# A change to a kernel

A Trainium2 kernel in raw Bass. Each change is traced through the code before it is run; then its result is given, and at the end why.

## The inputs

The reference program's inputs, by name, type and shape:

~~~text
x: float32 [1250, 1024]
src: int32 [41250]
dst: int32 [41250]
edge_weight: float32 [41250]
L0_gnn_bias: float32 [1024]
L0_mix_W_qkv: float32 [1024, 3072]
L0_mix_qn_w: float32 [1024]
L0_mix_kn_w: float32 [1024]
L0_mix_W_out: float32 [1024, 1024]
L0_mix_b_out: float32 [1024]
L0_ffn_norm_scale: float32 [1024]
L0_ffn_gate_w: float32 [1024, 8]
L0_ffn_gate_b: float32 [8]
L0_ffn_mlp1_w: float32 [8, 1024, 512]
L0_ffn_mlp1_b: float32 [8, 512]
L0_ffn_mlp2_w: float32 [8, 256, 1024]
L0_ffn_mlp2_b: float32 [8, 1024]
~~~

## The kernel

This version passes the check below. Parts that the changes do not touch are left out, as marked.

~~~python
from contextlib import ExitStack
import concourse.bass as bass
from concourse import mybir
F32 = mybir.dt.float32
F16 = mybir.dt.float16
I32 = mybir.dt.int32
U32 = mybir.dt.uint32
ALU = mybir.AluOpType
ACT = mybir.ActivationFunctionType
AX = mybir.AxisListType
ENG = mybir.EngineType
P = 128
N, D = 1250, 1024
TT = 125
NT = N // TT
KT = D // P
HEADS = 16
PAIRS = HEADS // 2
AT_UNITS = PAIRS * NT // 2
E, HID = 8, 256
# ... lines 21 to 29 left out
STEPS = (GROUPS + 2) * G
# ... lines 31 to 37 left out
PIECES = 32
EARLY = 2 * NT + 2
HALF = PIECE // 2
QUARTER = PIECE // 4
QUARTERS = 4 * (PIECES - EARLY)
assert QUARTERS == 4 * NT
BLOCKS = (2 * N + E * (P - 1)) // P
SX = 32.0
SW = 256.0
ST = 16.0
# ... lines 48 to 56 left out
TOP = 212800
def build_gps_layer(nc, x, edges, gnn_bias, w_qkv, qn_w, kn_w, w_flat, b_out,
# ... lines 59 to 63 left out
    with ExitStack() as ctx:
        arena = ctx.enter_context(nc.sbuf_tensor("arena", [P, TOP // 4], F32))
        bank = [ctx.enter_context(nc.psum_tensor(f"bank{b}", [P, 512], F32)) for b in range(6)]
        windows = ctx.enter_context(nc.psum_tensor("windows", [P, G * P], F32))
        bank += [windows[:, 0:512], windows[:, 512:1024]]
        sem = lambda name: ctx.enter_context(nc.semaphore(name))
# ... lines 70 to 95 left out
        S = Place(S_AT, TOP)
        ident = S([P])
# ... lines 98 to 106 left out
        key16 = S([STEPS], F16); lo16 = S([STEPS], F16); whi16 = S([STEPS], F16); wlo = S([STEPS], F16)
        slot_at = S([STEPS], I32); base_at = S([GROUPS + 2], I32)
        one_hot_at = S.at
        one_hot = [S([3, G * P], F16) for _ in range(2)]
# ... lines 111 to 114 left out
        wq_first = S([2, KT, P], F16)
        xt = view(XNT_AT, [2, KT, N], F16)
        wkv = view(A_AT, [2, KT, 2048], F16)
        ut = view(A_AT, [KT, N])
        ut16 = view(A_AT, [KT, 2 * NT // 2, AW], F16)
        tail = Place(A_AT + 40000, A_AT + 65536)
        t_hl = [view(tail.at + h * 4 * D, [2, D], F16) for h in range(2)]
        kvn = tail([PAIRS, P])
        kvt = tail([2, PAIRS * P], F16)
# ... lines 124 to 126 left out
        wq = [wq_first, tail([2, KT, P], F16)]
        acc_lo_part = [tail([8 * P], F16) for _ in range(6)]
# ... lines 129 to 132 left out
        quarter_part = [tail([2, QUARTER], F16)]
        w_acc = view(C_AT, [WINDOWS * P])
        C = Place(C_AT, S_AT)
# ... lines 136 to 150 left out
        part = [B([2, HALF], F16) for _ in range(2)]
# ... lines 152 to 154 left out
        kt_ = [B([D], F16) for _ in range(2)]
        vt_ = [B([PAIRS, 130], F16) for _ in range(2)]
        junk = B([512], F16)
        xs = [B([D]) for _ in range(2)] + xs_late
        B.at = B_AT + 2 * PIECE * 4
        acc_lo_part += [B([8 * P], F16) for _ in range(2)]
        wo = view(B_AT, [2, KT, D], F16)
        acc_hi_part = view(table_at, [WINDOWS // 8, 8 * P], F16)
        T = Place(table_at, TOP)
# ... lines 164 to 170 stand in the diff
        after_quarter = T.at
# ... lines 172 to 177 stand in the diff
        wg = view(C_AT, [2, KT, D], F16)
        slot_off = [B_AT, XNT_AT, A_AT + 40000]
        eslot = [(view(o, [2, KT * 512], F16), view(o + 16384, [2, 2 * D], F16)) for o in slot_off]
        arena16 = arena[:, :].bitcast(F16)
        C = Place(C_AT, S_AT)
        bias = C([3 * BIAS])
        T = C
        hb = T([2 * HID]); glu = T([HID]); lin = T([HID]); sg = T([HID]); act = T([HID])
        actT = T([2, 2, P], F16)
        blk_i = T([BLOCKS], I32); bias_i = T([BLOCKS], I32); exp_i = T([BLOCKS], I32); base_i = T([E + 1], I32)
        T2 = Place(table_at, TOP)
        rows = [T2([2 * D], F16) for _ in range(2)]
        row_idx = [T2([1], I32) for _ in range(2)]
        rowT = [T2([2 * KT, P], F16) for _ in range(2)]
# ... lines 192 to 194 left out
        oh = [R([NT, E]) for _ in range(2)]
        both = R([NT, E]); rank = R([NT, E]); tot = R([NT, E]); pre = R([NT, E])
        cnt = R([E]); cnt_i = R([E], I32); nblk = R([E]); cum = R([E + 1])
        ge = R([BLOCKS, E - 1]); moved = R([BLOCKS, E - 1]); moves = R([2, E - 1])
        e_iota = R([NT, E]); b_iota = R([BLOCKS]); expf = R([BLOCKS]); expf2 = R([BLOCKS]); offf = R([2, BLOCKS])
# ... lines 200 to 203 left out
        place_hot = R([2 * NT, P], F16); block_token = R([2 * NT, BLOCKS], F16); block_hot = R([2 * NT, BLOCKS])
        R2 = Place(A_AT, A_AT + 40000)
        block_p = R2([2, 2 * NT, BLOCKS], F16); p_hl = R2([2, 2 * NT], F16)
        prob = R([2, NT]); pe_ = R([NT]); pden = R([NT]); idx_f = R([NT, E])
# ... lines 208 to 225 left out
        qk_ready = sem("qk_ready"); q_sq = sem("q_sq"); m_mm = sem("m_mm"); m_hi = sem("m_hi"); m_done = sem("m_done")
# ... lines 227 to 230 left out
        acc_hi = sem("acc_hi"); acc_lo = sem("acc_lo")
        acc_out = sem("acc_out")
        wg_in = [sem(f"wg_in{h}") for h in range(2)]; wo_in = [sem(f"wo_in{h}") for h in range(2)]; mixc_in = sem("mixc_in"); mixc_ready = sem("mixc_ready")
        xm_in = [sem(f"xm_in{h}") for h in range(2)]
        xb_ready = sem("xb_ready"); mix_mm = sem("mix_mm"); x1_half = sem("x1_half")
        xn2_ready = sem("xn2_ready"); base_ready = sem("base_ready")
        base_out = [sem(f"base_out{h}") for h in range(2)]
# ... lines 238 to 244 stand in the diff
        slots_ready = sem("slots_ready"); token_mm = sem("token_mm"); tokens_ready = sem("tokens_ready")
        w_slot_in = sem("w_slot_in"); expert_ready = sem("expert_ready")
        row_in = [sem(f"row_in{h}") for h in range(2)]; idx_ready = sem("idx_ready")
        turn_in = [sem(f"turn_in{h}") for h in range(2)]
        h_mm = sem("h_mm"); h_evac = sem("h_evac"); glu_ready = sem("glu_ready"); sg_ready = sem("sg_ready")
        act_ready = sem("act_ready"); at_psum = sem("at_psum"); a_hi = sem("a_hi"); a_done = sem("a_done")
        y_mm = sem("y_mm"); y_ready = sem("y_ready")
# ... lines 252 to 260 left out
            def done(self, ins):
                self.n += 1
                ins.then_inc(self.s, 1)
                self.eng.wait_ge(self.s, self.base + self.n)
# ... lines 265 to 271 left out
        def apart(eng):
            eng.sem_inc(passed, 1)
        def tok(i, n=TT):
            return bass.ds(i * TT, n)
# ... lines 276 to 300 left out
        def splits(unit):
# ... lines 302 to 312 left out
        def quarters(i, a=0, b=None):
            n = QUARTERS_OF[i]
            return range(first_quarter[i] + a, first_quarter[i] + (n if b is None else min(b, n)))
# ... lines 316 to 322 left out
        def _(sp):
# ... lines 324 to 403 left out
            sp.dma_start(bias_b, gnn_bias.partition_broadcast(P)).then_inc(mixc_in, 16)
            sp.dma_start(tm[1], b_out.partition_broadcast(P)).then_inc(mixc_in, 16)
            sp.wait_ge(q_mm, 21)
            sp.dma_start(scale_b, norm_scale.partition_broadcast(P)).then_inc(mixc_in, 16)
            sp.dma_start(gate_f, gate_w).then_inc(mixc_in, 16)
            sp.dma_start(gate_bias, gate_b.partition_broadcast(P)).then_inc(mixc_in, 16)
# ... lines 410 to 417 left out
            sp.wait_ge(eps_mm, 3)
            sp.dma_start(out[N:N + P, :], x[0:P, :]).then_inc(spare_in, 16)
            def quarter_rows(ref, q):
                return ref[EARLY + q // 4, :, q % 4 * QUARTER:(q % 4 + 1) * QUARTER]
            def quarter_ask(q):
                sp.dma_start(quarter[q % 2], quarter_rows(w_flat, q)).then_inc(quarter_in[q % 2], 16)
# ... lines 424 to 433 stand in the diff
                h = i % 2
                sp.wait_ge(t_lo, i + 1)
                tile_dma(sp, t_rows[i], t_hl[h].rearrange("p a b -> p (a b)"), t_out[h])
                sp.wait_ge(base_ready, i + 1)
                tile_dma(sp, base_rows[i], xm[h], base_out[h])
            def load_mixed(i):
# ... lines 440 to 444 left out
            for i in range(2, NT):
                store_mixed(i - 1)
                next_quarters(quarters(i, 0, 1))
                if i + 1 < NT:
                    load_mixed(i + 1)
                next_quarters(quarters(i, 1))
# ... lines 451 to 464 left out
            for h in range(2):
                sp.wait_ge(quarter_out[h], 16 * QUARTERS)
# ... lines 467 to 475 left out
            for e in range(3, E):
# ... lines 477 to 484 left out
        def _(pool):
# ... lines 486 to 488 left out
            st.done(pool.memset(ident, 0.0))
            pool.affine_select(out=ident, in_=ident, pattern=[[-1, P]], compare_op=ALU.not_equal, fill=1.0,
# ... lines 491 to 500 left out
            for tile_, v in ((eps_x, EPS_LN / (SX * SX)), (eps_k, EPS_Q * 65536.0), (eps_den, 64e-12 * EPS_Q),
                             (eps_b, EPS_LN), (eps_t, EPS_T / (ST * ST))):
# ... lines 503 to 508 left out
            pool.memset(qss, 0.0).then_inc(kv_zero, 1)
            st.done(pool.memset(head_mask, 0.0))
            for a in (0, 64):
                pool.memset(head_mask[a:a + 64, a:a + 64], 1.0).then_inc(kv_zero, 1)
            def attend_lo(j, g, unit):
                pool.wait_ge(at_hi, unit + 1)
                pool.tensor_tensor(ut16[:, j, bass.ds(2 * g + 1, 1), :].rearrange("p o n -> p (o n)"), att[j % 2],
                                   ut16[:, j, bass.ds(2 * g, 1), :].rearrange("p o n -> p (o n)"), ALU.subtract).then_inc(at_done, 1)
            for j in range(PAIRS):
                attend_lo(j, 0, j)
            pool.wait_ge(mixc_in, 80)
            pool.tensor_tensor(bias_b, bias_b, tm[1], ALU.add).then_inc(mixc_ready, 1)
            pool.wait_ge(mixc_ready, 1)
            def mix_in(i, h, t):
                pool.wait_ge(xm_in[h], 32 * (t + 1))
                pool.tensor_tensor(xm[h][0:TT], xm[h][0:TT], bias_b[0:TT], ALU.add).then_inc(xb_ready, 1)
            def mix_out(i, h):
                pool.wait_ge(t_ready, i + 1)
                pool.tensor_tensor(xm[h][0:TT], xm[h][0:TT], xn2[0:TT], ALU.add).then_inc(base_ready, 1)
            mix_in(0, 0, 0)
            for j in range(4):
                attend_lo(j, 1, PAIRS + j)
            mix_in(1, 1, 0)
            for j in (4, 5):
                attend_lo(j, 1, PAIRS + j)
            mix_out(0, 0)
            for j in (6, 7):
                attend_lo(j, 1, PAIRS + j)
            mix_in(2, 0, 1)
            for t in range(1, NT // 2 - 1):
                for h in range(2):
                    i = 2 * t + h
                    attend_lo(4 * h, t + 1, PAIRS * (t + 1) + 4 * h)
                    mix_out(i - 1, 1 - h)
                    for j in range(4 * h + 1, 4 * h + 4):
                        attend_lo(j, t + 1, PAIRS * (t + 1) + j)
# ... lines 545 to 550 left out
            for tile_, pattern, mult in ((e_iota, [[0, NT], [1, E]], 0), (b_iota, [[1, BLOCKS]], 0),
# ... lines 552 to 554 left out
            for e in range(E - 1):
# ... lines 556 to 559 left out
            def gather(b, s):
                pool.tensor_copy(row_idx[s], tok_of[:, bass.ds(b, 1)]).then_inc(idx_ready, 1)
                pool.wait_ge(idx_ready, b + 1)
                apart(pool)
                pool.indirect_dma_start(out=rows[s], out_offset=None, in_=t_dram,
                                        in_offset=bass.IndirectOffsetOnAxis(ap=row_idx[s], axis=0)).then_inc(row_in[s], 16)
            def add_block(b, s):
                pool.tensor_copy(to_idx[s], to_of[:, bass.ds(b, 1)]).then_inc(to_ready, 1)
                pool.wait_ge(to_ready, b + 1)
                pool.wait_ge(y_scaled, b + 1)
                if not (isinstance(b, int) and b == 0):
                    pool.wait_ge(y_added, 16 * b)
                apart(pool)
                pool.indirect_dma_start(out=out, out_offset=bass.IndirectOffsetOnAxis(ap=to_idx[s], axis=0), in_=ysb[s], in_offset=None,
                                        compute_op=ALU.add).then_inc(y_added, 16)
# ... lines 575 to 591 left out
        def _(pe):
# ... lines 593 to 596 left out
            def first_counts():
                pe.wait_ge(table_step, 1)
                for r in range(3):
                    for q in range(r):
                        pe.matmul(bank[7][:, r:r + 1], ones[0:rows_of[q], :], n_win[0:rows_of[q], q:q + 1], start=(q == 0), stop=False)
                    mm = pe.matmul(bank[7][:, r:r + 1], upper[0:rows_of[r], :], n_win[0:rows_of[r], r:r + 1], start=(r == 0), stop=True)
                mm.then_inc(table_mm, 1)
            def table_column(c, b):
                for r in range(3):
                    n = rows_of[r]
                    lhs, rhs = (ones[0:n, :], win_pick) if c == 3 else ((key_c, lo_c, ew)[c][0:n, r, :], pick)
                    mm = pe.matmul(bank[b][:, 0:STEPS], lhs, rhs[0:n, r, :], start=(r == 0), stop=(r == 2))
                mm.then_inc(table_mm, 1)
            def xt_half(i, half):
                o = bank[xt_bank(i, half)]
                for k in range(4):
                    mm = pe.transpose(o[:, k * TT:(k + 1) * TT], xs[i % 4][0:TT, (4 * half + k) * P:(4 * half + k + 1) * P], ident[0:TT, 0:TT])
                mm.then_inc(xt_psum, 1)
            def kv_unit(i, b, c0):
                for k in range(KT):
                    for n, (l, r) in enumerate(((0, 0), (0, 1), (1, 0))):
                        mm = pe.matmul(bank[b][0:TT, :], xt[:, l, k, tok(i)], wkv[:, r, k, c0:c0 + 512],
                                       start=(k == 0 and n == 0), stop=(k == KT - 1 and n == 2))
                mm.then_inc(kv_mm, 1)
            def kv_sums():
                for p in range(PAIRS):
                    for l, r in ((0, 0), (0, 1), (1, 0)):
                        mm = pe.matmul(bank[3 + p // 3][:, (p % 3) * 130:(p % 3) * 130 + 129], kt_[l][0:TT, p * P:(p + 1) * P],
                                       vt_[r][0:TT, p, 0:129], start=False, stop=False, skip_group_check=True)
                mm.then_inc(kv_used, 1)
# ... lines 627 to 631 left out
            def steps(n, zero_with=None, slot=None):
# ... lines 633 to 642 left out
                for j in range(G):
# ... lines 644 to 646 left out
                    mm = pe.matmul(o, key_lo, lo, start=False, stop=False, skip_group_check=True)
                mm.then_inc(step_mm, 1)
# ... lines 649 to 711 left out
            def kv_turn():
                pe.wait_ge(kvn_ready, 1)
                for p in range(PAIRS):
                    mm = pe.transpose(bank[3 + p // 4][:, (p % 4) * P:(p % 4 + 1) * P], kvn[:, p, :], ident)
                mm.then_inc(kvt_psum, 1)
            def wo_fold(n):
# ... lines 718 to 724 left out
                for c, (l, r) in enumerate(((0, 0), (0, 1), (1, 0))):
                    mm = pe.matmul(bank[fold_bank(n)][:, :], kvt[:, l, k * P:(k + 1) * P], wo[:, r, k, half * 512:half * 512 + 512], start=(c == 0), stop=(c == 2))
                mm.then_inc(m_mm, 1)
# ... lines 728 to 730 left out
            def attend_unit(j, g, unit, early=False):
                if early:
                    pe.wait_ge(eps_ready, 1)
                if unit >= 2:
                    pe.wait_ge(at_f, START + unit - 1)
                pe.matmul(bank[unit_bank(unit)][:, 0:AW], head_mask, ut[:, j, g * AW:(g + 1) * AW], start=True, stop=True).then_inc(at_mm, 1)
            any_x = xt[:, 0, 0, 0:512]
            def q_units(t, first=False, last=False):
                for u in range(6):
# ... lines 740 to 743 left out
                    pe.wait_ge(q_evac, START + 6 * t + (max(u - 2, 0) if isinstance(t, int) and t == 0 else u - 2))
                    for k in range(KT):
# ... lines 746 to 749 left out
                        for c, (l, r) in enumerate(((0, 0), (1, 0), (0, 1))):
                            mm = pe.matmul(bank[u % 3][:, 0:n], wq[h][:, l, k, :], xt[:, r, k, a:a + n],
                                           start=(k == 0 and c == 0), stop=(k == KT - 1 and c == 2))
                    mm.then_inc(q_mm, 1)
# ... lines 754 to 760 left out
                    if last:
# ... lines 762 to 765 left out
                        if u >= 4:
                            attend_unit(2 * u - 7, 0, 2 * u - 7, early=True)
# ... lines 768 to 776 left out
            def attend_part(t, h, o, half, a, b):
                c0 = half * 512
                for k in range(a, b):
                    for c, (l, r) in enumerate(((0, 0), (0, 1), (1, 0))):
                        mm = pe.matmul(o[half][0:TT, :], ut16[:, k, bass.ds(2 * t + l, 1), h * TT:(h + 1) * TT].rearrange("p o n -> p (o n)"),
                                       wo[:, r, k, c0:c0 + 512], start=False, stop=(k == KT - 1 and c == 2))
                if b == KT:
                    mm.then_inc(mix_mm, 1)
# ... lines 785 to 796 left out
            for j in range(4, PAIRS + 4):
                attend_unit(j % PAIRS, j // PAIRS, j)
# ... lines 799 to 801 left out
            pe.wait_ge(at_done, START + PAIRS)
            for i, half in ((0, 0), (0, 1), (1, 0), (1, 1)):
                attend_unit(4 + 2 * i + half, 1, PAIRS + 4 + 2 * i + half)
                attend_part(0, i, (bank[0:2], bank[6:8])[i], half, 0, 8)
            def mix_tile(i, h, t, attend=True):
                for half in range(2):
                    pe.wait_ge(x1_half, 2 * i - 1 + half)
                    if attend:
                        attend_unit(4 * h + half, t + 1, PAIRS * (t + 1) + 4 * h + half)
                    graph_part(i, bank[0:2], half, 0, KT)
                if h == 0:
                    pe.wait_ge(at_done, START + PAIRS * (t + 1))
                for half in range(2):
                    if attend:
# ... lines 816 to 842 stand in the diff
            pe.matmul(bank[1][:, 0:NT * E], ones[0:TT, :], both[0:TT].rearrange("p a b -> p (a b)"), start=True, stop=True).then_inc(route_mm, 1)
            pe.wait_ge(slots_ready, 1)
            for u in range(2 * NT):
                mm = pe.matmul(bank[4][:, 0:BLOCKS], place_hot[0:TT, u, :], block_token[0:TT, u, :], start=(u == 0), stop=(u == 2 * NT - 1))
            mm.then_inc(token_mm, 1)
            pe.wait_ge(probs_ready, 1)
            for u in range(2 * NT):
                for c in range(2):
                    mm = pe.matmul(bank[1][:, 0:BLOCKS], place_hot[0:TT, u, :], block_p[0:TT, c, u, :], start=(u == 0 and c == 0), stop=(u == 2 * NT - 1 and c == 1))
            mm.then_inc(prob_mm, 1)
            def up(b, s, q, off, half):
# ... lines 854 to 856 left out
                for k in range(4 * half, 4 * half + 4):
                    for c, (l, r) in enumerate(((0, 0), (0, 1), (1, 0))):
                        mm = pe.matmul(bank[6][:, :], rowT[s][:, l * KT + k, :], arena16[:, bass.ds(off + (r * KT + k) * 512, 512)],
                                       start=(k == 0 and c == 0), stop=(k == KT - 1 and c == 2))
                if half == 1:
                    mm.then_inc(h_mm, 1)
            def act_T(b):
                pe.wait_ge(act_ready, b + 1)
                for k in range(2):
                    mm = pe.transpose(bank[7][:, k * P:(k + 1) * P], act[:, k * P:(k + 1) * P], ident)
                mm.then_inc(at_psum, 1)
            def down(b):
                off = pe.value_load(blk_i[0:1, bass.ds(b, 1)], min_val=0, max_val=TOP // 2 - 12288)
                pe.wait_ge(a_done, b + 1)
                pe.wait_ge(y_ready, START + b)
                for half in range(2):
                    for k in range(2):
                        for c, (l, r) in enumerate(((0, 0), (0, 1), (1, 0))):
                            mm = pe.matmul(bank[half][:, :], actT[:, l, k, :], arena16[:, bass.ds(off + 8192 + r * 2048 + k * D + half * 512, 512)],
                                           start=(k == 0 and c == 0), stop=(k == 1 and c == 2))
                mm.then_inc(y_mm, 1)
            def expert_block(b, s, q, first=False):
                off = pe.value_load(blk_i[0:1, bass.ds(b, 1)], min_val=0, max_val=TOP // 2 - 12288)
                need = pe.value_load(exp_i[0:1, bass.ds(b, 1)], min_val=0, max_val=E)
# ... lines 881 to 897 left out
        def _(act_e):
# ... lines 899 to 904 left out
            def xt_hi_half(i, half):
                a_.wait_ge(xt_psum, 2 * i + half + 1)
                a_.activation(xt[:, 0, 4 * half:4 * half + 4, tok(i)], bank[xt_bank(i, half)][:, 0:4 * TT].rearrange("p (k n) -> p k n", n=TT), ACT.Copy).then_inc(xt_hi, 1)
            def first_sqrt():
                a_.wait_ge(stat_ready, 1)
                a_.activation(ln_sd[0:TT, 0, :], ln_mv[0:TT, 0, 1:2], ACT.Sqrt, bias=eps_x[0:TT], scale=1.0 / (SX * SX)).then_inc(sd_ready, 1)
            def row_sums(i):
                b, st_ = i % 4, row_st[0:TT, i % 2, :]
                a_.wait_ge(x_in[b], 32 * (i // 4 + 1))
                a_.activation(xs[b][0:TT], xs[b][0:TT], ACT.Copy, accum_out=st_[:, 0:1]).then_inc(row_sum, 1)
                a_.wait_ge(row_sum, i)
                a_.activation(st_[:, 1:2], st_[:, 0:1], ACT.Copy, scale=-1.0 / D).then_inc(row_mean, 1)
# ... lines 917 to 922 left out
            def row_root(i):
                st_ = row_st[0:TT, i % 2, :]
                a_.wait_ge(row_var, i)
                a_.activation(st_[:, 5:6], st_[:, 4:5], ACT.Sqrt, bias=eps_x[0:TT], scale=1.0 / (D * SX * SX)).then_inc(row_sd, 1)
            def row_norm(i):
                b, st_ = i % 4, row_st[0:TT, i % 2, :]
                a_.wait_ge(row_rs, i)
                a_.activation(xs[b][0:TT], xs[b][0:TT], ACT.Identity, bias=st_[:, 7:8], scale=st_[:, 6:7]).then_inc(xn_ready, 1)
            def wkv_part_hi(m):
                a_.wait_ge(wide_in[m % 4], 16 * (m // 4 + 1))
                a_.activation(wkv_part(0, m), wide_part(m), ACT.Copy, scale=SW).then_inc(wkv_hi, 1)
            def piece_hi(n):
# ... lines 935 to 939 left out
                a_.activation(part[n % 2][:, 0, :], stage[n % 2], ACT.Copy, scale=SW).then_inc(part_hi, 1)
# ... lines 941 to 947 left out
            def v_half(i, c):
                a_.wait_ge(kv_mm, 4 * i + 3 + c)
                a_.activation(vt_[0][0:TT, 4 * c:4 * c + 4, 0:P], bank[2 - c][0:TT, :].rearrange("p (a b) -> p a b", b=P),
                              ACT.Copy, scale=tiny[0:TT, 4:5]).then_inc(v_hi, 1)
            def k_root(i):
                a_.wait_ge(k_ss, i + 1)
                a_.activation(tiny[0:TT, 3:4], tiny[0:TT, 2:3], ACT.Sqrt, bias=eps_k[0:TT], scale=2.0 ** -20).then_inc(k_sd, 1)
# ... lines 955 to 981 left out
            def zero_sums(k):
                a_.activation(w_acc[:, k * D:(k + 1) * D].rearrange("p (a b) -> p a b", b=P), zeros.unsqueeze(1).to_broadcast([P, KT, P]), ACT.Copy).then_inc(acc_zero, 1)
            def zero_windows(n):
                if n < KV_GROUPS:
                    a_.wait_ge(acc_done, START + n)
                    a_.activation(windows[:, :].rearrange("p (a b) -> p a b", b=P), zeros.unsqueeze(1).to_broadcast([P, G, P]), ACT.Copy).then_inc(win_zero, 1)
# ... lines 988 to 1045 left out
            def kvt_copy():
                a_.wait_ge(kvt_psum, 1)
                for b in range(2):
                    a_.activation(kvt[:, 0, 4 * b * P:4 * (b + 1) * P], bank[3 + b][:, :], ACT.Copy).then_inc(kvt_hi, 1)
            def fold_hi(n):
                k, half = divmod(n, 2)
                a_.wait_ge(m_mm, n + 1)
                a_.activation(wo[:, 0, k, half * 512:half * 512 + 512], bank[fold_bank(n)][:, :], ACT.Copy, scale=FOLD).then_inc(m_hi, 1)
            a_.wait_ge(qk_ready, 1)
            def acc_part_hi(k):
                a_.activation(acc_hi_part[:, k, :], w_acc[:, k * D:(k + 1) * D], ACT.Copy).then_inc(acc_hi, 1)
            def eps_part(g):
# ... lines 1058 to 1060 left out
                a_.activation(eps_row[:, GRP[g][0]:sum(GRP[g])], bank[SQUARES[g]][:, 0:GRP[g][1]], ACT.Sqrt, bias=eps_den, scale=64e-12 / D).then_inc(eps_ready, 1)
            def attend_hi(j, g, unit):
                a_.wait_ge(at_f, START + unit + 1)
                a_.activation(ut16[:, j, 2 * g, :], att[j % 2], ACT.Copy).then_inc(at_hi, 1)
            def q_turn(t, first=False, last=False):
                for u in range(6):
                    h, g = divmod(u, 3)
                    a, n = GRP[g]
                    if last and u >= 4:
                        attend_hi(2 * u - 8, 0, 2 * u - 8)
                    a_.wait_ge(q_mm, 6 * t + u + 1)
                    a_.wait_ge(q_split, START + max(6 * t + u - 1, 0))
                    a_.activation(usq[u % 2][:, 0:n], bank[u % 3][:, 0:n], ACT.Square, scale=1.0 / (SX * SW)).then_inc(q_sq, 1)
                    a_.activation(ut[:, 2 * t + h, a:a + n], bank[u % 3][:, 0:n], ACT.Relu, scale=ks_sum[:, 2 * t + h:2 * t + h + 1]).then_inc(q_evac, 1)
                    if first and u == 3:
                        kvt_copy()
                    if last:
# ... lines 1078 to 1081 left out
                        if u >= 4:
                            attend_hi(2 * u - 7, 0, 2 * u - 7)
# ... lines 1084 to 1088 left out
            q_turn(1)
            q_turn(2)
            q_turn(3, last=True)
            for g in (1, 2):
                eps_part(g)
            def mix_sqrt(i, h):
                a_.wait_ge(stat2_ready, 2 * i + 1)
# ... lines 1096 to 1106 stand in the diff
                a_.wait_ge(t_out[h], 32 * (i // 2))
                a_.activation(t_hl[h][0:TT, 0, :], tm[h][0:TT], ACT.Copy).then_inc(t_hi, 1)
            def quarter_split(q):
                a_.wait_ge(quarter_in[q % 2], 16 * (q // 2 + 1))
                if q >= 2:
                    a_.wait_ge(quarter_out[q % 2], 32 * (q // 2))
                a_.activation(quarter_part[q % 2][:, 0, :], quarter[q % 2], ACT.Copy, scale=SW).then_inc(quarter_hi, 1)
            for j in range(4, PAIRS):
                attend_hi(j, 0, j)
# ... lines 1116 to 1149 stand in the diff
                a_.wait_ge(row_in[s], 16 * (q + 1))
                if not first:
                    a_.wait_ge(h_mm, b - 1)
                apart(a_)
                a_.dma_start_transpose(rowT[s], rows[s]).then_inc(turn_in[s], 16)
            def act_hi(b):
                a_.wait_ge(at_psum, b + 1)
                a_.wait_ge(y_mm, b)
                a_.activation(actT[:, 0, :, :], bank[7][:, 0:2 * P].rearrange("p (k n) -> p k n", n=P), ACT.Copy).then_inc(a_hi, 1)
            def sigmoid(b):
                a_.wait_ge(glu_ready, b + 1)
                a_.wait_ge(act_ready, b)
                a_.activation(sg, glu, ACT.Sigmoid, scale=1.702).then_inc(sg_ready, 1)
            def scale_y(b, s):
                a_.wait_ge(y_ready, START + b + 1)
                a_.activation(ysb[s], ysb[s], ACT.Copy, scale=p_of[:, bass.ds(b, 1)]).then_inc(y_scaled, 1)
# ... lines 1166 to 1185 left out
        def _(v):
# ... lines 1187 to 1191 left out
            def window_counts():
# ... lines 1193 to 1199 left out
                st.done(v.scalar_tensor_tensor(flat(key_c), flat(key_c), float(D // P), flat(hi_f), ALU.mult, ALU.add))
                st.done(v.tensor_tensor(flat(key_c), flat(key_c), flat(big), ALU.add))
# ... lines 1202 to 1205 left out
                st.done(v.tensor_scalar(w_prev, prev_w, float(WINDOWS - 1), 1.0, ALU.min, ALU.add))
# ... lines 1207 to 1209 left out
                v.scalar_tensor_tensor(n_win, w_last, 1.0, w_first, ALU.add, ALU.subtract).then_inc(table_step, 1)
# ... lines 1211 to 1220 left out
            def read_windows():
                v.wait_ge(table_mm, 3)
                v.tensor_copy(win_f, bank[7][:, 0:STEPS])
                v.tensor_scalar(wsc, bank[6][:, 0:STEPS], SW, None, ALU.mult).then_inc(table_read, 1)
# ... lines 1225 to 1237 left out
            def first_norm():
# ... lines 1239 to 1245 left out
                v.tensor_scalar(xs[0][0:TT], xs[0][0:TT], ln_mv[0:TT, 0, 0:1], ln_rs[0:TT, 0, :], ALU.subtract, ALU.mult).then_inc(xn_first, 1)
            def row_variance(i):
                st_ = row_st[0:TT, i % 2, :]
                v.wait_ge(row_sq, 2 * i)
                v.tensor_tensor(st_[:, 4:5], st_[:, 2:3], st_[:, 3:4], ALU.add).then_inc(row_var, 1)
# ... lines 1251 to 1255 left out
            def xt_lo_half(i, half):
                v.wait_ge(xt_hi, 2 * i + half + 1)
                v.tensor_tensor(xt[:, 1, 4 * half:4 * half + 4, tok(i)], bank[xt_bank(i, half)][:, 0:4 * TT].rearrange("p (k n) -> p k n", n=TT),
                                xt[:, 0, 4 * half:4 * half + 4, tok(i)], ALU.subtract).then_inc(xt_done, 1)
            def wkv_part_lo(m):
                v.wait_ge(wkv_hi, m + 1)
                v.scalar_tensor_tensor(wkv_part(1, m), wide_part(m), SW, wkv_part(0, m), ALU.mult, ALU.subtract).then_inc(wkv_lo, 1)
# ... lines 1263 to 1274 left out
            def accumulate(n):
# ... lines 1276 to 1281 left out
                v.tensor_tensor(w_acc[:, bass.ds(at[0], G * P)], windows[:, :], w_acc[:, bass.ds(at[0], G * P)], ALU.add).then_inc(acc_done, 1)
# ... lines 1283 to 1286 left out
            def piece_lo(n):
                h = n % 2
                v.wait_ge(part_hi, n + 1)
                v.scalar_tensor_tensor(part[h][:, 1, :], stage[h], SW, part[h][:, 0, :], ALU.mult, ALU.subtract).then_inc(piece_done, 1)
            def k_weighted(i, c):
# ... lines 1292 to 1294 left out
                v.scalar_tensor_tensor(kw[0:TT], bank[c][0:TT, :], 1.0 / SW, knw[0:TT, c * 512:(c + 1) * 512], ALU.mult, ALU.mult).then_inc(kw_ready, 1)
            def k_low(i, c):
                v.wait_ge(k_hi, 2 * i + c + 1)
                v.scalar_tensor_tensor(kt_[1][0:TT, c * 512:(c + 1) * 512], kw[0:TT], 0.0, kt_[0][0:TT, c * 512:(c + 1) * 512], ALU.max, ALU.subtract).then_inc(k_lo, 1)
            def v_half(i, c):
                v.wait_ge(v_hi, 2 * i + c + 1)
                v.scalar_tensor_tensor(vt_[1][0:TT, 4 * c:4 * c + 4, 0:P], bank[2 - c][0:TT, :].rearrange("p (a b) -> p a b", b=P),
                                       tiny[0:TT, 4:5], vt_[0][0:TT, 4 * c:4 * c + 4, 0:P], ALU.mult, ALU.subtract).then_inc(v_lo, 1)
            def k_sum():
                v.tensor_tensor(tiny[0:TT, 2:3], tiny[0:TT, 0:1], tiny[0:TT, 1:2], ALU.add).then_inc(k_ss, 1)
            def norm_of_k(i):
# ... lines 1306 to 1309 left out
                v.scalar_tensor_tensor(vt_[1][0:TT, :, P], ones[0:TT, 0:PAIRS], tiny[0:TT, 5:6], vt_[0][0:TT, :, P], ALU.mult, ALU.subtract).then_inc(k_rs, 1)
# ... lines 1311 to 1392 left out
            v.tensor_scalar(qnw, qnw, 1.0 / SW, None, ALU.mult).then_inc(qn_ready, 1)
# ... lines 1394 to 1417 left out
            def fold_lo(n):
# ... lines 1419 to 1421 left out
                v.scalar_tensor_tensor(wo[:, 1, k, c], bank[fold_bank(n)][:, :], FOLD, wo[:, 0, k, c], ALU.mult, ALU.subtract).then_inc(m_done, 1)
            def acc_part_lo(k):
                v.wait_ge(acc_hi, k + 1)
                v.tensor_tensor(acc_lo_part[k], w_acc[:, k * D:(k + 1) * D], acc_hi_part[:, k, :], ALU.subtract).then_inc(acc_lo, 1)
            def q_unit(t, u):
# ... lines 1427 to 1430 left out
                v.tensor_tensor(qss[:, g, 0:n], qss[:, g, 0:n], usq[u % 2][:, 0:n], ALU.add).then_inc(q_split, 1)
            def attend_unit(j, g, unit):
                o, a = bank[unit_bank(unit)], att[j % 2]
                cols = slice(g * AW, (g + 1) * AW)
                if unit == 0:
                    v.wait_ge(eps_ready, 1)
                v.wait_ge(at_mm, unit + 1)
                if unit >= 2:
                    v.wait_ge(at_done, START + unit - 1)
                st.done(v.tensor_tensor(a, o[:, 0:AW], eps_row[:, cols], ALU.add))
                st.done(v.reciprocal(a, a))
                v.scalar_tensor_tensor(a, ut[:, j, cols], SQ, a, ALU.mult, ALU.mult).then_inc(at_f, 1)
            def q_turn(t, first=False, last=False):
                for u in range(6):
# ... lines 1445 to 1447 left out
                    if last and u >= 4:
                        attend_unit(2 * u - 8, 0, 2 * u - 8)
# ... lines 1450 to 1454 left out
                    if last:
                        for f in folds(u):
                            fold_lo(f)
                        if u >= 4:
                            attend_unit(2 * u - 7, 0, 2 * u - 7)
# ... lines 1460 to 1465 left out
            for j in range(4, PAIRS):
                attend_unit(j, 0, j)
            def add_half(i, h, half):
                c = slice(half * 512, half * 512 + 512)
                o = bank[6 + half] if i == 1 else bank[half]
                v.wait_ge(xb_ready, i + 1)
                v.wait_ge(mix_mm, 2 * i + half + 1)
                v.scalar_tensor_tensor(xm[h][0:TT, c], o[0:TT, :], 1.0 / (SX * SW), xm[h][0:TT, c], ALU.mult, ALU.add).then_inc(x1_half, 1)
            def mix_norm(i, t, h):
                v.wait_ge(x1_half, 2 * i + 2)
                v.bn_stats(ln_st[0:TT, h, 0:6], xm[h][0:TT, 0:512])
                st.done(v.bn_stats(ln_st[0:TT, h, 6:12], xm[h][0:TT, 512:1024]))
                apart(v)
                v.bn_aggr(ln_mv[0:TT, h, :], ln_st[0:TT, h, :]).then_inc(stat2_ready, 1)
                v.wait_ge(sd2_ready, 2 * i + 1)
                st.done(v.reciprocal(ln_rs[0:TT, h, :], ln_sd[0:TT, h, :]))
                v.tensor_scalar(tiny[0:TT, 0:1], ln_mv[0:TT, h, 1:2], ln_rs[0:TT, h, :], ln_rs[0:TT, h, :], ALU.mult, ALU.mult).then_inc(stat2_ready, 1)
                v.wait_ge(base_ready, i)
# ... lines 1484 to 1490 stand in the diff
                v.wait_ge(t_hi, i + 1)
# ... lines 1492 to 1498 stand in the diff
                v.scalar_tensor_tensor(quarter_part[q % 2][:, 1, :], quarter[q % 2], SW, quarter_part[q % 2][:, 0, :], ALU.mult, ALU.subtract).then_inc(quarter_lo, 1)
            for j in range(2):
                attend_unit(j, 1, PAIRS + j)
            for half in range(2):
                attend_unit(2 + half, 1, PAIRS + 2 + half)
            for half in range(2):
                attend_unit(4 + half, 1, PAIRS + 4 + half)
                add_half(0, 0, half)
            mix_norm(0, 0, 0)
            for half in range(2):
# ... lines 1509 to 1551 stand in the diff
            v.wait_ge(route_iota, 5 + 2 * (E - 1))
            for i in range(NT):
                ins = v.max(top_v[0:TT, i, :], logits[0:TT, i, :])
            st.done(ins)
            for i in range(NT):
                ins = v.max_index(top_i[0:TT, i, :], top_v[0:TT, i, :], logits[0:TT, i, :])
            st.done(ins)
            v.tensor_tensor(pe_[0:TT], top_v[0:TT, :, 1], top_v[0:TT, :, 0], ALU.subtract).then_inc(route_exp, 1)
            st.done(v.tensor_copy(flat(idx_f[0:TT]), flat(top_i[0:TT])))
            for c in range(2):
                ins = v.tensor_tensor(oh[c][0:TT], e_iota[0:TT], idx_f[0:TT, :, c:c + 1].to_broadcast([TT, NT, E]), ALU.is_equal)
            st.done(ins)
            v.tensor_tensor(flat(both[0:TT]), flat(oh[0][0:TT]), flat(oh[1][0:TT]), ALU.add).then_inc(route_mm, 1)
            v.wait_ge(route_mm, 2)
            v.memset(pre[:, 0, :], 0.0)
            st.done(v.tensor_copy(flat(tot), bank[1][:, 0:NT * E]))
            for i in range(1, NT):
                st.done(v.tensor_tensor(pre[:, i, :], pre[:, i - 1, :], tot[:, i - 1, :], ALU.add))
            st.done(v.tensor_tensor(cnt, pre[:, NT - 1, :], tot[:, NT - 1, :], ALU.add))
            st.done(v.tensor_scalar(cnt_i, cnt, float(P - 1), None, ALU.add))
# ... lines 1572 to 1574 left out
            for e in range(E):
                st.done(v.tensor_tensor(cum[:, e + 1:e + 2], cum[:, e:e + 1], nblk[:, e:e + 1], ALU.add))
# ... lines 1577 to 1579 left out
            st.done(v.tensor_tensor(ge, b_iota.unsqueeze(2).to_broadcast([P, BLOCKS, E - 1]),
                                    cum[:, 1:E].unsqueeze(1).to_broadcast([P, BLOCKS, E - 1]), ALU.is_ge))
            st.done(v.tensor_reduce(expf, ge, AX.X, ALU.add))
            for c, to in enumerate((blk_i, bias_i)):
                st.done(v.tensor_tensor(moved, ge, moves[:, c:c + 1, :].to_broadcast([P, BLOCKS, E - 1]), ALU.mult))
                st.done(v.tensor_reduce(expf2, moved, AX.X, ALU.add))
                v.tensor_tensor(to, expf2, offf[:, c, :], ALU.add)
            st.done(v.tensor_copy(exp_i, expf))
            v.sem_inc(count_in, 1)
            st.done(v.tensor_tensor(flat(rank[0:TT]), bank[0][0:TT, 0:NT * E], flat(pre[0:TT]), ALU.add))
            st.done(v.scalar_tensor_tensor(rank[0:TT], cum[0:TT, 0:E].unsqueeze(1).to_broadcast([TT, NT, E]), float(P), rank[0:TT], ALU.mult, ALU.add))
            for c in range(2):
                st.done(v.tensor_tensor(flat(oh[c][0:TT]), flat(oh[c][0:TT]), flat(rank[0:TT]), ALU.mult))
                ins = v.tensor_reduce(slot_f[0:TT, c * NT:(c + 1) * NT], oh[c][0:TT], AX.X, ALU.add)
# ... lines 1594 to 1607 left out
            v.tensor_scalar(tok_of, bank[4][:, 0:BLOCKS], -1.0, 0.0, ALU.add, ALU.max).then_inc(tokens_ready, 1)
# ... lines 1609 to 1623 left out
            def swiglu(b):
                at = v.value_load(bias_i[0:1, bass.ds(b, 1)], min_val=0, max_val=2 * BIAS)
                v.wait_ge(h_mm, b + 1)
                v.scalar_tensor_tensor(hb, bank[6][:, :], 1.0 / (ST * SW), bias[:, bass.ds(at, 2 * HID)], ALU.mult, ALU.add).then_inc(h_evac, 1)
# ... lines 1628 to 1635 left out
            def act_lo(b):
                v.wait_ge(a_hi, b + 1)
                v.tensor_tensor(actT[:, 1, :, :], bank[7][:, 0:2 * P].rearrange("p (k n) -> p k n", n=P), actT[:, 0, :, :], ALU.subtract).then_inc(a_done, 1)
# ... lines 1639 to 1702 left out
~~~

## The check

Each version is built for the chip and then run in the instruction-level simulator with its race detector on. The run must end, and the outputs must be finite and agree with the reference within bounds. A version can fail by a data race, a semaphore race, a deadlock, NaN or inf, wrong values, a read of memory that it has not written, or a refusal by the build. The simulator fills memory that was never written with NaN and refuses most reads of bytes that still belong to an earlier tile.

## Change 1, to the kernel above

~~~diff
--- before.py
+++ after.py
@@ -164,7 +164,7 @@
         xm = [T([D]) for _ in range(2)]
         tm = [T([D]) for _ in range(2)]
         xn2 = T([D])
-        tt = T([KT, TT])
+        tt = T([2 * KT, P], F16)
         logits = T([NT, E]); top_v = T([NT, E]); top_i = T([NT, E], U32)
         quarter.append(T([QUARTER]))
         quarter_part.append(T([2, QUARTER], F16))
@@ -172,6 +172,7 @@
         bias_b = T([D]); scale_b = T([D])
         gate_f = T([KT * E])
         gate_bias = T([E])
+        gate16 = T([KT, 2 * E], F16); low_logits = T([E])
         Q = Place(stage_at, after_quarter)
         usq = [Q([GW]) for _ in range(2)]
         qss = Q([3, GW])
@@ -238,7 +239,7 @@
         sd2_ready = sem("sd2_ready"); stat2_ready = sem("stat2_ready")
         t_ready = sem("t_ready"); t_hi = sem("t_hi"); t_lo = sem("t_lo")
         t_out = [sem(f"t_out{h}") for h in range(2)]
-        tt_psum = sem("tt_psum"); tt_done = sem("tt_done")
+        tt_in = sem("tt_in"); gate_hi = sem("gate_hi"); gate_lo = sem("gate_lo")
         gate_mm = sem("gate_mm"); gate_done = sem("gate_done")
         route_iota = sem("route_iota"); route_mm = sem("route_mm")
         count_in = sem("count_in"); route_exp = sem("route_exp"); pexp_in = sem("pexp_in")
@@ -424,10 +425,10 @@
             def next_quarters(qs):
                 for q in qs:
                     sp.wait_ge(quarter_lo, q + 1)
+                    if q + 2 < QUARTERS:
+                        quarter_ask(q + 2)
                     for hl in range(2):
                         sp.dma_start(quarter_rows(split_dram[hl], q), quarter_part[q % 2][:, hl, :]).then_inc(quarter_out[q % 2], 16)
-                    if q + 2 < QUARTERS:
-                        quarter_ask(q + 2)
             for q in range(2):
                 quarter_ask(q)
             def store_mixed(i):
@@ -816,27 +817,19 @@
                         j = 4 * h + 2 + half
                         attend_unit(j, t + 1, PAIRS * (t + 1) + j)
                     attend_part(t, h, bank[0:2], half, 0, KT)
-            def gate_tile(i, h):
-                pe.wait_ge(t_ready, i + 1)
-                if not (isinstance(i, int) and i == 0):
-                    pe.wait_ge(tt_done, 2 * i)
-                for k in range(KT):
-                    mm = pe.transpose(bank[4 + k // 4][:, (k % 4) * TT:(k % 4 + 1) * TT], tm[h][0:TT, k * P:(k + 1) * P], ident[0:TT, 0:TT])
-                mm.then_inc(tt_psum, 1)
             def gate_logits(i):
-                pe.wait_ge(tt_done, 2 * (i + 1))
+                pe.wait_ge(tt_in, 16 * (i + 1))
                 pe.wait_ge(gate_done, START + i)
                 for k in range(KT):
-                    mm = pe.matmul(bank[6][0:TT, 0:E], tt[:, k, :], gate_f[:, k * E:(k + 1) * E], start=(k == 0), stop=(k == KT - 1))
+                    pe.matmul(bank[6][0:TT, 0:2 * E], tt[:, k, 0:TT], gate16[:, k, :], start=(k == 0), stop=False)
+                for k in range(KT):
+                    mm = pe.matmul(bank[6][0:TT, 0:E], tt[:, KT + k, 0:TT], gate16[:, k, 0:E], start=False, stop=(k == KT - 1))
                 mm.then_inc(gate_mm, 1)
-            gate_tile(0, 0)
-            pe.wait_ge(mixc_in, 80)
+            pe.wait_ge(gate_lo, 1)
             for i in range(2, NT):
                 mix_tile(i, i % 2, i // 2, attend=i < NT - 2)
                 gate_logits(i - 2)
-                gate_tile(i - 1, 1 - i % 2)
             gate_logits(NT - 2)
-            gate_tile(NT - 1, 1)
             gate_logits(NT - 1)
             pe.wait_ge(route_mm, 1)
             pe.matmul(bank[0][0:TT, 0:NT * E], upper[0:TT, 0:TT], both[0:TT].rearrange("p a b -> p (a b)"), start=True, stop=True)
@@ -1096,11 +1089,11 @@
                 a_.activation(ln_sd[0:TT, h, :], ln_mv[0:TT, h, 1:2], ACT.Sqrt, bias=eps_b[0:TT]).then_inc(sd2_ready, 1)
                 a_.wait_ge(stat2_ready, 2 * i + 2)
                 a_.activation(tiny[0:TT, 1:2], tiny[0:TT, 0:1], ACT.Sqrt, bias=eps_t[0:TT], scale=1.0 / (ST * ST)).then_inc(sd2_ready, 1)
-            def tt_copy(i):
-                a_.wait_ge(tt_psum, i + 1)
+            def gate_turn(i):
+                a_.wait_ge(t_lo, i + 1)
                 a_.wait_ge(gate_mm, START + i)
-                for b in range(2):
-                    a_.activation(tt[:, 4 * b:4 * b + 4, :], bank[4 + b][:, 0:4 * TT].rearrange("p (k n) -> p k n", n=TT), ACT.Copy).then_inc(tt_done, 1)
+                apart(a_)
+                a_.dma_start_transpose(tt, t_hl[i % 2].rearrange("p a b -> p (a b)")).then_inc(tt_in, 16)
             def split_hi(i):
                 h = i % 2
                 a_.wait_ge(t_ready, i + 1)
@@ -1116,34 +1109,36 @@
             for j in range(6):
                 attend_hi(j, 1, PAIRS + j)
             mix_sqrt(0, 0)
+            a_.wait_ge(mixc_in, 80)
+            a_.activation(gate16[:, :, 0:E], gate_f.rearrange("p (k e) -> p k e", e=E), ACT.Copy, scale=SW).then_inc(gate_hi, 1)
             for j in range(6, PAIRS):
                 attend_hi(j, 1, PAIRS + j)
             split_hi(0)
-            tt_copy(0)
-            for i in range(2, NT - 2):
+            for i in range(2, NT):
                 t, h = divmod(i, 2)
+                unit = PAIRS * (t + 1) + 4 * h
+                attend = i < NT - 2
                 qs = list(quarters(i))
-                attend_hi(4 * h, t + 1, PAIRS * (t + 1) + 4 * h)
                 mix_sqrt(i - 1, 1 - h)
-                for j in range(1, 4):
-                    quarter_split(qs[j - 1])
-                    if j == 1:
-                        split_hi(i - 1)
-                    attend_hi(4 * h + j, t + 1, PAIRS * (t + 1) + 4 * h + j)
-                for q in qs[3:]:
+                gate_turn(i - 2)
+                split_hi(i - 1)
+                if attend:
+                    attend_hi(4 * h, t + 1, unit)
+                    attend_hi(4 * h + 1, t + 1, unit + 1)
+                for q in qs[0:2]:
                     quarter_split(q)
-                tt_copy(i - 1)
-            for i in range(NT - 2, NT):
-                mix_sqrt(i - 1, 1 - i % 2)
-                for q in quarters(i, 0, 1):
+                if attend:
+                    attend_hi(4 * h + 2, t + 1, unit + 2)
+                for q in qs[2:4]:
                     quarter_split(q)
-                split_hi(i - 1)
-                for q in quarters(i, 1):
+                if attend:
+                    attend_hi(4 * h + 3, t + 1, unit + 3)
+                for q in qs[4:]:
                     quarter_split(q)
-                tt_copy(i - 1)
             mix_sqrt(NT - 1, 1)
+            gate_turn(NT - 2)
             split_hi(NT - 1)
-            tt_copy(NT - 1)
+            gate_turn(NT - 1)
             a_.wait_ge(route_exp, 1)
             a_.activation(pe_[0:TT], pe_[0:TT], ACT.Exp).then_inc(pexp_in, 1)
             def turn(b, s, q, first=False):
@@ -1484,7 +1479,7 @@
                 v.tensor_scalar(xn2[0:TT], xm[h][0:TT], ln_mv[0:TT, h, 0:1], ln_rs[0:TT, h, :], ALU.subtract, ALU.mult).then_inc(xn2_ready, 1)
                 v.wait_ge(sd2_ready, 2 * i + 2)
                 st.done(v.reciprocal(tiny[0:TT, 2:3], tiny[0:TT, 1:2]))
-                v.wait_ge(tt_psum, max(i - 1, 0))
+                v.wait_ge(t_lo, max(i - 1, 0))
                 v.wait_ge(xn2_ready, i + 1)
                 v.scalar_tensor_tensor(tm[h][0:TT], xn2[0:TT], tiny[0:TT, 2:3], scale_b[0:TT], ALU.mult, ALU.mult).then_inc(t_ready, 1)
             def split_lo(i):
@@ -1492,7 +1487,8 @@
                 v.tensor_tensor(t_hl[i % 2][0:TT, 1, :], tm[i % 2][0:TT], t_hl[i % 2][0:TT, 0, :], ALU.subtract).then_inc(t_lo, 1)
             def gate(i):
                 v.wait_ge(gate_mm, START + i + 1)
-                v.scalar_tensor_tensor(logits[0:TT, bass.ds(i, 1), :].rearrange("p a b -> p (a b)"), bank[6][0:TT, 0:E], 1.0 / ST, gate_bias[0:TT],
+                st.done(v.scalar_tensor_tensor(low_logits[0:TT], bank[6][0:TT, E:2 * E], 1.0 / (ST * SW), gate_bias[0:TT], ALU.mult, ALU.add))
+                v.scalar_tensor_tensor(logits[0:TT, i, :], bank[6][0:TT, 0:E], 1.0 / (ST * SW), low_logits[0:TT],
                                        ALU.mult, ALU.add).then_inc(gate_done, 1)
             def quarter_split(q):
                 v.wait_ge(quarter_hi, q + 1)
@@ -1509,43 +1505,36 @@
                 attend_unit(6 + half, 1, PAIRS + 6 + half)
                 add_half(1, 1, half)
             split_lo(0)
-            for i in range(2, NT - 2):
+            v.wait_ge(gate_hi, 1)
+            v.scalar_tensor_tensor(gate16[:, :, E:2 * E], gate_f.rearrange("p (k e) -> p k e", e=E), SW, gate16[:, :, 0:E], ALU.mult, ALU.subtract).then_inc(gate_lo, 1)
+            for i in range(2, NT):
                 t, h = divmod(i, 2)
                 unit = PAIRS * (t + 1) + 4 * h
+                attend = i < NT - 2
                 qs = list(quarters(i))
-                attend_unit(4 * h, t + 1, unit)
                 mix_norm(i - 1, (i - 1) // 2, 1 - h)
                 if i > 2:
                     gate(i - 3)
-                quarter_split(qs[0])
-                attend_unit(4 * h + 1, t + 1, unit + 1)
+                if attend:
+                    attend_unit(4 * h, t + 1, unit)
                 split_lo(i - 1)
-                quarter_split(qs[1])
-                attend_unit(4 * h + 2, t + 1, unit + 2)
-                quarter_split(qs[2])
+                if attend:
+                    attend_unit(4 * h + 1, t + 1, unit + 1)
+                for q in qs[0:2]:
+                    quarter_split(q)
+                if attend:
+                    attend_unit(4 * h + 2, t + 1, unit + 2)
+                for q in qs[2:4]:
+                    quarter_split(q)
                 add_half(i, h, 0)
-                attend_unit(4 * h + 3, t + 1, unit + 3)
-                quarter_split(qs[3])
-                add_half(i, h, 1)
+                if attend:
+                    attend_unit(4 * h + 3, t + 1, unit + 3)
                 for q in qs[4:]:
                     quarter_split(q)
-            for i in range(NT - 2, NT):
-                mix_norm(i - 1, (i - 1) // 2, 1 - i % 2)
-                gate(i - 3)
-                for q in quarters(i, 0, 1):
-                    quarter_split(q)
-                split_lo(i - 1)
-                for q in quarters(i, 1, 3):
-                    quarter_split(q)
-                add_half(i, i % 2, 0)
-                for q in quarters(i, 3, 4):
-                    quarter_split(q)
-                add_half(i, i % 2, 1)
-                for q in quarters(i, 4):
-                    quarter_split(q)
+                add_half(i, h, 1)
             mix_norm(NT - 1, NT // 2 - 1, 1)
+            gate(NT - 3)
             split_lo(NT - 1)
-            gate(NT - 3)
             gate(NT - 2)
             gate(NT - 1)
             v.wait_ge(gate_done, START + NT)
~~~

### Trace

1. Diff in order.
- `tt` becomes [16,128] F16 (4096 B, was 4000).
- `gate16` [8,16] F16 (256 B) and `low_logits` (32 B) are added.
- Semaphores `tt_in`, `gate_hi`, `gate_lo` replace `tt_psum`, `tt_done`.
- SP asks for quarter q+2 before the two stores of quarter q.
- PE drops `gate_tile` (banks 4, 5). `gate_logits` uses fp16 and 16 columns of bank 6.
- Act drops `tt_copy`; `gate_turn` transposes `t_hl` by DMA. Act also writes the hi half of `gate16`, and its loop is merged.
- Vector: the `tm` guard waits on `t_lo`, `gate` has two steps, the lo half of `gate16` is written, and the loops are merged.

2. Space and alignment. Growth is 96+256+32 = 384 B. `PIECE` and `table_at` are left out, so no total can be formed. `tt` starts five 4096 B buffers after the start of `T`. The source offset is 40000 = 32*1250 from `A_AT`.

3. Transpose layout. The source is [128, 2048] fp16, the destination [128,16,128], the same shapes as `rowT[s]` from `rows[s]`. Block c holds columns c*128 to c*128+127, so blocks 0..7 are hi and 8..15 are lo. PE reads `tt[:, k, 0:TT]` and `tt[:, KT + k, 0:TT]`, which match. The Trainium skill's DMA page allows a 2-byte transpose into SBUF from the ACT queue, with a partition count that is a multiple of 16; 128 satisfies this, and ACT is the only transposing queue seen here.

4. Are rows 125..127 of `t_hl` ever written? `split_hi` and `split_lo` write 0:TT only. `t_hl[0]` lies on `kvn` and `t_hl[1]` on `kvt` (4096 B each). `kvt_copy` writes `kvt[:, 0, ...]` on all partitions, and PE transposes `kvn` with the full `ident`. The older `wkv` view covered all of it too. So the bytes are written, though in `t_hl[0]` they are fp32 halves that may look like fp16 NaN. They land in columns 125..127 of `tt`, which no matmul reads. A finiteness check on a pure move would be the only exposure.

5. Can `split_hi(i)` overwrite `t_hl` while turn i-2 reads it? Before `split_hi(2)` Act passes `gate_turn(1)`, which waits `gate_mm` START+1. That is logits 0, which waited `tt_in` 16, so turn 0 has landed. In the middle, `split_hi(5)` follows `gate_turn(4)`: `gate_mm` START+4, logits 3, `tt_in` 64. At the end, `gate_turn(8)` stands before `split_hi(9)`: START+8, logits 7, `tt_in` 128, turn 7 landed. `split_lo` follows through `t_hi`. Each turn is ordered with the one before, so a `tt_in` threshold cannot be met by parts of two turns.

6. Overwrite of `tt`: `gate_turn(i)` waits `gate_mm` START+i, so logits i-1 has finished reading. The turn's data come from `t_lo` i+1, after both halves.

7. `tm` guard. The readers are now the two splits and the early bias add. `mix_norm(2)` waits `t_lo` 1, so tile 0 is fully split; `mix_norm(9)` waits 8, tile 7. `b_out` in `tm[1]` is read by Pool before `mix_in`, and `xb_ready` orders Vector behind that.

8. Gate weights. Five DMAs give `mixc_in` 80, which Act waits. `gate_hi` precedes the lo write and `gate_lo` precedes PE's loop. Vector's `gate_bias` read is behind Pool's wait at 80. `low_logits` is read after `st.done`. Its next overwrite is behind `gate_mm`, which is behind the previous `gate_done`.

9. Bank 6. `gate_logits(0)` follows `mix_tile(2)`, whose second wait is `x1_half` 4, so `add_half(1, ...)` is over. The first matmul has start=True over 16 columns; the rest accumulate, and k = KT-1 of the second loop stops on columns 0:8. By the PSUM page of the Trainium skill, stop has no effect on the data and start clears the bank's bits, so columns 8:16 hold hi*glo and 0:8 hold (hi+lo)*ghi. The sum over ST*SW is right; only lo*lo is dropped. Whether the group check objects to the narrower stop is not shown; the bank is stopped by its last matmul.

10. Deadlock, trip i=2. Vector runs `mix_norm(1)`, with Act's `mix_sqrt(1)` beside it. Act's `gate_turn(0)` needs `t_lo` 1, already given by `split_lo(0)`. `split_hi(1)` needs `t_ready` 2, which does not depend on Act's later work. Trip i=5: `gate(2)` needs logits 2, issued after `mix_tile(4)`, whose `mix_mm` Vector already consumed in `add_half(4, 1)`. Logits 2 needs turn 2 (Act trip 4) and `gate(1)` (Vector trip 4). No cycle appears. Last: logits 7 after `mix_tile(9)` needs turn 7 (Act trip 9) and `gate(6)` (Vector trip 9). Then `gate(7)`, turns 8 and 9, logits 8 and 9, `gate(8)` and `gate(9)` follow.

11. Attention order. `attend_unit` 4h+3 on Vector needs `at_done` of unit 4h+1; Act does that unit before any quarter, Pool after `mix_out(i-1)`, whose `t_ready` i came first. PE's 4h+2 needs `at_f` of 4h, given before the quarters. `add_half(i, h, 0)` precedes 4h+3 in both Vector's and PE's order.

12. Quarters. Slices 0:2, 2:4, 4: cover each list once, in the same order on Act and Vector, and empty slices do no harm. The early ask overwrites `quarter[q % 2]` only after `quarter_lo` q+1, hence after both readers. The stores read `quarter_part`, guarded by `quarter_out`. SP's `load_mixed(i+1)` sits between the first quarter and the rest; its printed neighbour needs `base_ready` i, supplied without later quarters.

13. Later reuse of `t_hl`. `slot_off[2]` is `A_AT + 40000`, so expert slot 2 covers both `t_hl` buffers. Formerly SP's stores were their last readers; now turns 8 and 9 also read them from the Act queue. Full `t_out` would not imply `tt_in` 160, and `quarter_out` does not either. DMAs on different queues have no order without a semaphore. The waits before that load stand in left-out lines (451 to 464, 467 to 475), so a wait on later routing or `gate_mm` can be neither shown nor excluded. This stays open.

14. Weighing. The printed lines close layout, weights, buffer reuse in the loop, PSUM and progress. The riskiest new access is the transpose's read of `t_hl`; inside the loop `a_.wait_ge(gate_mm, START + i)` closes it, and after the loop only unseen SP lines can. No fault is established by the printed lines, so the forecast is a pass, with a race on slot 2 as the leading alternative.

Verdict before the run: it passes the check (chance of passing: 63 in 100).

### Result

The version produced NaN or inf.

~~~text
NonfiniteError: arena has 51 nan elements, 0.0194549560546875%
~~~

## Trying a fix

Step 4 found it: 51 elements being 0.0194549560546875% makes 262144, exactly the 128 x 2048 fp16 source of `gate_turn`. The NaN likely sit in `t_hl[0]` rows 125 to 127, old `kvn` halves. Both buffers need finite spare rows before `t_ready`, after the folds' last read.

~~~diff
--- before.py
+++ after.py
@@ -1501,4 +1501,6 @@
                 attend_unit(4 + half, 1, PAIRS + 4 + half)
                 add_half(0, 0, half)
+            for h in range(2):
+                st.done(v.memset(t_hl[h][96:P, :, :], 0.0))
             mix_norm(0, 0, 0)
             for half in range(2):
~~~

Vector clears partitions 96 to 127 after `add_half(0, 0, 1)` has seen `mix_mm` 2, hence after the folds that read `kvt`. `st.done` puts both clears before `t_ready` 1, so `split_hi` rewrites rows 96 to 124 afterwards and rows 125 to 127 stay zero. No space is added. The main risk is the fault the stop may have hidden: the load of expert slot 2 against the last two transposes, whose waits are left out. Chance of passing: 66 in 100.

The patched version passed the check.

The run confirms that finite spare rows clear the message; it was not run on a chip. The patch only quiets the check: it makes the spare rows finite, while no printed result depended on them. Its "Both buffers need" is unproven for `t_hl[1]`, which lies on fp16 `kvt`. That `kvn` left the NaN, and that the unseen fold calls precede `mix_mm` 2, are guesses at left-out lines. Two `st.done` waits hold Vector before `mix_norm(0, 0, 0)`. The 262144 elements fit the transpose's source and its destination alike, so the message alone does not pick the source.

## Why change 1 failed

The check lists NaN as a failure of its own, and that a read operand must be finite is inferred from a message about on-chip memory. `gate_turn` reads all 128 rows of `t_hl[i % 2]`, while `split_hi` and `split_lo` write only `0:TT`; the version passed once the other rows were zero. Before the change, the printed `pe.transpose` read only `tm[h][0:TT, ...]`.

On a chip the transpose only moves data, and the NaN lands in columns 125 to 127 of each block, while PE reads `0:TT`. By the code, only the checker objects. Not run on a chip.

The trace in hindsight. Step 4 named the rows that the patch then had to clear, but discounted them because no matmul reads those columns of `tt`, leaving "a finiteness check on a pure move" as an unweighed exposure. Step 14 dropped it and named slot 2 as the leading alternative. Its claim that `a_.wait_ge(gate_mm, START + i)` closes the transpose's read of `t_hl` inside the loop is false: that wait settles the order of the accesses, not what rows 125 to 127 hold.

The count could have been made beforehand: 3 rows × 1024 fp32 words, with about 1 low half in 32 having an all-ones exponent, make a NaN very likely even if part of `kvn` is zero.

Step 13's doubt about late turns against expert slot 2 was not borne out. The patched version keeps `gate_turn(NT - 2)` and `gate_turn(NT - 1)` as the change has them, and the race detector reported nothing. Which left-out wait orders the load is not shown. The numbers in steps 5 and 10 recount correctly.

To carry over. When a padded 128-row DMA transpose replaces one limited to the valid rows, check what the spare source rows hold in the new dtype; fp32 leftovers read as fp16 can trip a finiteness check even if their outputs are never used.
